# A change to a kernel

A Trainium2 kernel in Tile for eight cores. Each change is traced through the code before it is run; then its result is given, and at the end why.

## The inputs

From the reference program:

~~~python
kernel_name = 'mk_xattn_seq_d1_seqx_r4_088bf2'
~~~

The reference program's inputs, by name, type and shape, before any split over the cores:

~~~text
x: bfloat16 [8, 112, 320]
ctx_2048: bfloat16 [8, 375, 512]
fside_S_0: bfloat16 [112]
L0_xattn_W_q: bfloat16 [320, 320]
L0_xattn_W_k: bfloat16 [512, 320]
L0_xattn_W_v: bfloat16 [512, 320]
L0_xattn_W_k_ip: bfloat16 [512, 320]
L0_xattn_W_v_ip: bfloat16 [512, 320]
L0_xattn_W_out: bfloat16 [320, 320]
L0_xattn_b_out: bfloat16 [320]
~~~

## The kernel

This version passes the check below.

~~~python
import numpy as np
import ml_dtypes
from concourse import mybir
from concourse.libnrt import PhysicalAddress, get_dma_mask_from_physical, logical_to_physical_core_id
BF = mybir.dt.bfloat16
F32 = mybir.dt.float32
ACT = mybir.ActivationFunctionType
ALU = mybir.AluOpType
AX = mybir.AxisListType
ET = mybir.EngineType
S, C, T, E = 112, 320, 375, 512
H, DH, NT = 20, 16, 4
TX = T - NT
TP = 384
TCH = [(0, 128), (128, 128), (256, 115)]
TROW = [128, 128, 119]
COFF = [0, 128, 192]
CORES = ("core_a", "core_b", "hbm")
BANK = 2048
W4 = 4 * S
QP = W4 + 16
OP = 8 * S + 16
OCH = [(0, 0), (64, 64), (192, 0)]
G1H = 8
LO, HI = 1e-15, 1e15
IPLIM = 40.0
GC = 3 * H + H * NT
GOOD = int(np.float32(GC * S + 100).view(np.int32))
def input_shard_spec():
    return {"x": (CORES, None, None), "ctx_2048": (CORES, None, None)}
def _consts():
    m = np.zeros((128, 10), np.float32)
    p = np.arange(128)
    m[:, 0] = 0.25 * ((p // 16) % 2 == 0)
    m[:, 1] = 0.25 * ((p // 16) % 2 == 1)
    m[p, 2 + p // 16] = 1.0
    return m
def kernel(tc, ins, outs):
    nc = tc.nc
    x, ctx, fs = ins["x"], ins["ctx_2048"], ins["fside_S_0"]
    wq, wk, wv = ins["L0_xattn_W_q"], ins["L0_xattn_W_k"], ins["L0_xattn_W_v"]
    wki, wvi, wo, bo = (ins["L0_xattn_W_k_ip"], ins["L0_xattn_W_v_ip"],
                        ins["L0_xattn_W_out"], ins["L0_xattn_b_out"])
    out = outs[0]
    cst_d = nc.inline_tensor(_consts().astype(ml_dtypes.bfloat16), name="cst")
    V, A, P, M = nc.vector, nc.scalar, nc.gpsimd, nc.tensor
    with tc.sbuf_pool(name="sb", bufs=1) as sb, tc.psum_pool(name="ps", bufs=1) as ps:
        def st(shape, dt, name):
            return sb.tile(shape, dt, name=name)
        cnt = [0]
        def pt(bank, shape, dt=F32):
            cnt[0] += 1
            return ps.tile(shape, dt, name=f"ps{cnt[0]}", tag=f"ps{cnt[0]}", offset=bank * BANK)
        cst = st([128, 10], BF, "cst_s")
        hm = st([128, 2], F32, "hm")
        ident = st([128, 128], BF, "ident")
        cx = st([128, 3, E], BF, "cx")
        xs = st([S, C], BF, "xs")
        wqs = st([128, 3, TP], BF, "wqs")
        wos = st([128, 3, C], BF, "wos")
        wks = st([128, 4, TP], BF, "wks")
        wvs = st([128, 4, C], BF, "wvs")
        wkis = st([128, 4, C], BF, "wkis")
        wvis = st([128, 4, C], BF, "wvis")
        fss = st([S, 1], BF, "fss")
        bos = st([1, C], BF, "bos")
        warm = st([128, 512], BF, "warm")
        tiny = st([128, 1], F32, "tiny")
        textT = st([128, 4, TP], BF, "textT")
        xT = st([128, 3, S], BF, "xT")
        qB = st([128, 2, 3, S], BF, "qB")
        kT = st([128, 3, TP], BF, "kT")
        G = st([128, 3, T], BF, "G")
        VA = st([128, 3, H, DH + 1 + NT], BF, "VA")
        ones = st([128, 128], BF, "ones")
        eall = st([128, 3, 3, OP], BF, "eall")
        pall = st([128, 5, 3, QP], BF, "pall")
        kB = st([128, 3, 32], BF, "kB")
        vB = st([128, 3, 80], BF, "vB")
        ipn = st([128, NT], F32, "ipn")
        ipr = st([128, NT], F32, "ipr")
        ipp = st([128, 2, 3, NT], F32, "ipp")
        gw = [st([128, T - i * 128], BF, f"gw{i}") for i in range(2)]
        gm = st([S, GC], BF, "gm")
        cl = st([S, H, 4], F32, "cl")
        bad = st([1, 1], F32, "bad")
        cnts = st([1, GC], F32, "cnts")
        en = [st([S, T], BF, f"en{i}") for i in range(2)]
        mx = st([S, H], F32, "mx")
        ipsq = st([128, 4, NT], BF, "ipsq")
        cm = st([128, H], F32, "cm")
        ipa = st([S, H, NT], F32, "ipa")
        vw = [st([128, C], BF, f"vw{g}") for g in range(2)]
        txt = st([S, H, DH], BF, "txt")
        pip = [st([S, 128], BF, f"pip{g}") for g in range(2)]
        fsf = st([S, 1], F32, "fsf")
        txtT = st([128, 3, S], BF, "txtT")
        pipT = [st([128, S], BF, f"pipT{g}") for g in range(2)]
        mine = st([S, C], BF, "mine")
        r4 = lambda w: w[:, :].rearrange("(c p) f -> p c f", p=128)
        for i, q in ((0, nc.sync), (1, nc.scalar), (2, nc.sync)):
            n = TROW[i]
            q.dma_start(out=cx[0:n, i, :], in_=ctx[0, i * 128:i * 128 + n, :])
        nc.scalar.dma_start(out=wks[:, :, 0:C], in_=r4(wk))
        nc.sync.dma_start(out=xs[:], in_=x[0])
        nc.sync.dma_start(out=cst[:], in_=cst_d[:, :])
        nc.sync.dma_start(out=wqs[:, 0:2, 0:C], in_=wq[0:256, :].rearrange("(c p) f -> p c f", p=128))
        nc.sync.dma_start(out=wqs[64:128, 2, 0:C], in_=wq[256:320, :])
        nc.sync.dma_start(out=wvs[:], in_=r4(wv))
        nc.sync.dma_start(out=wkis[:], in_=r4(wki))
        nc.sync.dma_start(out=wvis[:], in_=r4(wvi))
        nc.sync.dma_start(out=wos[:, 0, :], in_=wo[0:128, :])
        nc.sync.dma_start(out=wos[64:128, 1, :], in_=wo[128:192, :])
        nc.sync.dma_start(out=wos[:, 2, :], in_=wo[192:320, :])
        nc.sync.dma_start(out=fss[:], in_=fs[:].unsqueeze(1))
        nc.sync.dma_start(out=bos[:], in_=bo[:].unsqueeze(0))
        V.memset(warm[:], 0.0)
        V.memset(tiny[:], 1.0)
        P.memset(ident[:], 1.0)
        P.affine_select(ident[:], ident[:], pattern=[[-1, 128]], compare_op=ALU.is_equal, fill=0.0,
                        base=0, channel_multiplier=1)
        P.memset(textT[:, :, T:TP], 0.0)
        for i in range(2):
            P.memset(gw[i][:, 0:128], 1.0)
            P.memset(gw[i][:, 128:TX - i * 128], 2.0)
            P.memset(gw[i][:, TX - i * 128:], 1.0)
        P.memset(wqs[0:64, 2, :], 0.0)
        P.memset(ones[:], 1.0)
        P.memset(cm[:], -0.5)
        P.tensor_copy(hm[:], cst[:, 0:2])
        P.tensor_copy(wqs[:, :, C:], wqs[:, :, 256:C])
        P.tensor_copy(wks[:, :, C:], wks[:, :, 256:C])
        P.memset(VA[:, :, :, DH:DH + 1], 1.0)
        P.memset(eall[:, 0:2, :, 8 * S:], 0.0)
        P.memset(eall[:, 2, :, W4:W4 + 16], 0.0)
        P.memset(vB[:], 0.0)
        P.memset(pall[:, :, :, W4:], 0.0)
        P.memset(wos[0:64, 1, :], 0.0)
        P.memset(pip[0][:], 0.0)
        P.memset(pip[1][:], 0.0)
        P.memset(vw[0][:], 0.0)
        P.memset(vw[1][:], 0.0)
        with tc.manual_schedule(engines={ET.PE, ET.Activation, ET.DVE}):
            A.preload_act_table_set("natural_log_exp_and_others")
            A.activation(tiny[:], tiny[:], ACT.Exp)
            wp = pt(7, [128, 512])
            for _ in range(5):
                M.matmul(wp[:], lhsT=warm[:, 0:128], rhs=warm[:], start=True, stop=True)
            for i in range(3):
                n = TROW[i]
                p = pt(i, [128, 4, 128], BF)
                for c in range(4):
                    M.transpose(p[:, c, 0:n], cx[0:n, i, c * 128:(c + 1) * 128], ident[0:n, 0:n])
                (A.copy if i == 1 else V.tensor_copy)(textT[:, :, i * 128:i * 128 + n], p[:, :, 0:n])
            M.matmul(wp[:], lhsT=warm[:, 0:128], rhs=warm[:], start=True, stop=True)
            def cols(w, c, j):
                return w[:, c, 128 * j:128 * j + 128]
            def kt(j, b):
                p = pt(b, [128, TP])
                for c in range(4):
                    M.matmul(p[:], lhsT=cols(wks, c, j), rhs=textT[:, c, :], start=c == 0, stop=c == 3)
                (V.tensor_copy if j else A.copy)(kT[:, j, :], p[:])
            def gram(i, b):
                o, n = TCH[i]
                p = pt(b, [128, T - o])
                for c in range(4):
                    M.matmul(p[0:n, :], lhsT=textT[:, c, o:o + n], rhs=textT[:, c, o:T], start=c == 0, stop=c == 3)
                if i < 2:
                    V.tensor_tensor(G[0:n, i, o:], p[0:n, :], gw[i][0:n, :], ALU.mult)
                else:
                    V.tensor_copy(G[0:n, i, o:], p[0:n, :])
            def ipnorm():
                n2p = pt(2, [128, NT])
                for c in range(4):
                    M.matmul(n2p[:], lhsT=ones[:], rhs=ipsq[:, c, :], start=c == 0, stop=c == 3)
                V.tensor_scalar(ipn[:], n2p[:], 1e-24, 4.0, ALU.max, ALU.mult)
                P.tensor_tensor(ipr[:], ipn[:], cm[:, 0:NT], ALU.pow)
            def rnd(o, i):
                tt = [0, 0, 1, 1] if (o, i) == (2, 0) else [i] * 4
                p = pt(0, [128, 4, 512])
                rr = range(2, 4) if (o, i) == (2, 2) else range(4)
                for r in rr:
                    M.matmul(p[:, r, 0:2 * S].rearrange("p (e s) -> p e s", e=2),
                             lhsT=kT[32 * r:32 * r + 32, o, tt[r] * 128:tt[r] * 128 + 128],
                             rhs=qB[32 * r:32 * r + 32, :, o, :], start=True, stop=True)
                n = TCH[i][1]
                if o < 2:
                    d = eall[0:n, o, i, 0:8 * S].rearrange("p (r f) -> p r f", r=4)
                elif i == 0:
                    d = eall[0:n, o, 0:2, 0:W4].rearrange("p i (r f) -> p i r f", r=2)
                else:
                    d = eall[0:n, o, i, 0:W4].rearrange("p (r f) -> p r f", r=2)
                v = p[0:n, rr[0]:, 0:2 * S]
                A.activation(d, v.rearrange("p (i r) f -> p i r f", i=2) if (o, i) == (2, 0) else v, ACT.Exp)
            def vproj(i, b):
                o, n = TCH[i]
                p = pt(b, [128, C])
                for c in range(4):
                    M.matmul(p[0:n, :], lhsT=textT[:, c, o:o + n], rhs=wvs[:, c, :], start=c == 0, stop=c == 3)
                V.tensor_copy(VA[0:n, i, :, 0:DH], p[0:n, :].rearrange("p (h d) -> p h d", h=H))
                P.tensor_tensor(VA[0:n, i, :, DH + 1:], G[0:n, i, TX:].unsqueeze(1).broadcast_to([n, H, NT]),
                                ipr[0:n, :].unsqueeze(1).broadcast_to([n, H, NT]), ALU.mult)
            def eT(q, i, n):
                b = (q % 2) * W4
                return eall[0:n, q // 2, i, b:b + W4]
            def y(q, jj):
                oj, nj = TCH[jj]
                p = pt(4 + jj, [128, W4])
                for i in range(jj + 1):
                    n = TCH[i][1]
                    M.matmul(p[0:nj, :], lhsT=G[0:n, i, oj:oj + nj], rhs=eT(q, i, n), start=i == 0, stop=i == jj)
                V.tensor_tensor(pall[0:nj, q, jj, 0:W4], eT(q, jj, nj), p[0:nj, :], ALU.mult)
            def av(q, a, a0):
                for h in range(4):
                    b = (q % 2) * W4 + h * S
                    for i in range(3):
                        n = TCH[i][1]
                        M.matmul(a[:, a0 + h, 0:21], lhsT=eall[0:n, q // 2, i, b:b + 128], rhs=VA[0:n, i, 4 * q + h, :], start=i == 0, stop=i == 2)
            def nn(q, a, a0, ii=(0, 1, 2)):
                for h in range(4):
                    for i in ii:
                        n = TCH[i][1]
                        M.matmul(a[:, a0 + h, 21:22], lhsT=pall[0:n, q, i, h * S:h * S + 128], rhs=ones[0:n, 0:1], start=i == 0, stop=i == 2)
            def ipproj():
                p = pt(7, [128, 2, 3, NT])
                for g, w in ((0, wkis), (1, wvis)):
                    for j in range(3):
                        o = OCH[j][0] if g else COFF[j]
                        for c in range(4):
                            M.matmul(p[:, g, j, :], lhsT=w[:, c, o:o + 128], rhs=textT[:, c, TX:T], start=c == 0, stop=c == 3)
                V.tensor_copy(ipp[:], p[:])
                for j in range(3):
                    for g in range(2):
                        lo = OCH[j][1] if g else 0
                        nh = (128 - lo) // 16
                        c0 = 4 * (OCH[j][0] + lo) // 16
                        d = vB[lo:128, j, c0:c0 + nh * NT] if g else kB[:, j, :]
                        h0 = 2 + lo // 16
                        P.tensor_tensor(
                            d.rearrange("p (h m) -> p h m", m=NT),
                            ipp[lo:128, g, j, :].unsqueeze(1).broadcast_to([128 - lo, nh, NT]),
                            cst[lo:128, h0:h0 + nh].unsqueeze(2).broadcast_to([128 - lo, nh, NT]), ALU.mult)
            def ipscore():
                p = pt(7, [S, H * NT])
                for j in range(3):
                    k0 = 16 if j == 2 else 0
                    for e in range(2):
                        M.matmul(p[:, 32 * j:32 * j + 32 - k0], lhsT=qB[:, e, j, :], rhs=kB[:, j, k0:], start=e == 0, stop=e == 1)
                V.tensor_copy(ipa[:].rearrange("p h m -> p (h m)"), p[:])
                V.tensor_scalar(cl[:], ipa[:], -IPLIM, IPLIM, ALU.max, ALU.min)
                V.tensor_tensor(gm[:, 3 * H:].rearrange("p (h m) -> p h m", m=NT), cl[:], ipa[:], ALU.is_equal)
            def vwmm(g, b):
                h0, nh = (0, G1H) if g == 0 else (G1H, H - G1H)
                p = pt(b, [128, C])
                for j in range(3):
                    M.matmul(p[0:nh * NT, :], lhsT=vB[:, j, h0 * NT:(h0 + nh) * NT], rhs=wos[:, j, :], start=j == 0, stop=j == 2)
                A.copy(vw[g][0:nh * NT, :], p[0:nh * NT, :])
            class Grp:
                def __init__(self, g, h0, nh, a, tag=""):
                    self.g, self.h0, self.nh, self.a = g, h0, nh, a
                    t = lambda name, shape: st(shape, F32, f"{name}{g}{tag}")
                    self.D, self.D2, self.L, self.y, self.dn = (t(k, [S, nh]) for k in ("D", "D2", "L", "y", "dn"))
                    self.cl = t("cl", [S, nh, 2])
                    self.sm = t("sm", [S, nh, NT])
                def bc(self, v):
                    return v.unsqueeze(2).broadcast_to([S, self.nh, NT])
                def dd(self):
                    V.tensor_copy(self.D[:], self.a[0:S, :, DH])
                def rd(self):
                    V.reciprocal(self.dn[:], self.D[:])
                    V.scalar_tensor_tensor(self.D2[:], self.D[:], 1e-24, self.D[:], ALU.mult, ALU.mult)
                def text(self):
                    V.tensor_tensor(txt[:, self.h0:self.h0 + self.nh, :], self.a[0:S, :, 0:DH],
                                    self.dn[:].unsqueeze(2).broadcast_to([S, self.nh, DH]), ALU.mult)
                def rsq(self, h0, nh):
                    A.activation(self.L[:, h0:h0 + nh], self.a[0:S, h0:h0 + nh, 21], ACT.Ln)
                    A.activation(self.y[:, h0:h0 + nh], self.L[:, h0:h0 + nh], ACT.Exp, scale=-0.5)
                def good(self):
                    v = self.a[0:S, :, DH:22:21 - DH]
                    g = gm[:, 3 * self.h0:3 * (self.h0 + self.nh)].rearrange("p (h k) -> p h k", k=3)
                    V.tensor_scalar(self.cl[:], v, LO, HI, ALU.max, ALU.min)
                    V.tensor_tensor(g[:, :, 0:2], self.cl[:], v, ALU.is_equal)
                    V.tensor_tensor(g[:, :, 2], self.cl[:, :, 1], self.D2[:], ALU.is_ge)
                def sem(self):
                    V.tensor_tensor(self.sm[:], self.a[0:S, :, 17:21], self.bc(self.y[:]), ALU.mult)
                def add(self):
                    V.tensor_tensor(self.sm[:], self.sm[:], ipa[:, self.h0:self.h0 + self.nh, :], ALU.add)
                    A.activation(self.sm[:], self.sm[:], ACT.Exp)
                def tot(self):
                    V.tensor_reduce(self.dn[:], self.sm[:], AX.X, ALU.add)
                def inv(self):
                    V.reciprocal(self.dn[:], self.dn[:])
                def prob(self):
                    V.scalar_tensor_tensor(pip[self.g][:, 0:self.nh * NT].rearrange("p (h m) -> p h m", m=NT),
                                           self.sm[:], fsf[:, 0:1], self.bc(self.dn[:]), ALU.mult, ALU.mult)
                def safe_y(self):
                    V.tensor_copy(self.D[:], self.a[0:S, :, DH])
                    V.reciprocal(self.dn[:], self.D[:])
                    V.tensor_tensor(self.L[:], self.a[0:S, :, 21], self.dn[:], ALU.mult)
                    V.tensor_tensor(self.L[:], self.L[:], self.dn[:], ALU.mult)
                    V.tensor_scalar(self.L[:], self.L[:], 1e-24, None, ALU.max)
                    P.tensor_tensor(self.y[:], self.L[:], cm[0:S, 0:self.nh], ALU.pow)
                    V.tensor_tensor(self.y[:], self.y[:], self.dn[:], ALU.mult)
                def safe_add(self):
                    V.tensor_tensor(self.sm[:], self.sm[:], ipa[:, self.h0:self.h0 + self.nh, :], ALU.add)
                    V.tensor_reduce(self.D2[:], self.sm[:], AX.X, ALU.max)
                    V.tensor_tensor(self.sm[:], self.sm[:], self.bc(self.D2[:]), ALU.subtract)
                    A.activation(self.sm[:], self.sm[:], ACT.Exp)
            tf = txt[:].rearrange("p h d -> p (h d)")
            def res(po):
                for k in range(2):
                    f = slice(160 * k, 160 * k + 160)
                    M.matmul(po[k][:], lhsT=ident[0:S, 0:S], rhs=xs[:, f], start=True, stop=False)
                    M.matmul(po[k][:], lhsT=ones[0:1, 0:S], rhs=bos[:, f], start=False, stop=False)
            def acc(po, l, r, stop=False):
                for k in range(2):
                    M.matmul(po[k][:], lhsT=l, rhs=r[:, 160 * k:160 * k + 160], start=False, stop=stop)
            def outT(b, src, dst, eng):
                p = pt(b, [128, len(src), S], BF)
                for j, t in enumerate(src):
                    M.transpose(p[:, j, :], t, ident[0:S, 0:S])
                for j, t in enumerate(dst):
                    eng(t, p[:, j, :])
            V.tensor_tensor(ipsq[:], textT[:, :, TX:T], textT[:, :, TX:T], ALU.mult)
            kt(0, 4)
            p = pt(3, [128, 3, S], BF)
            for j in range(3):
                M.transpose(p[:, j, :], xs[:, COFF[j]:COFF[j] + 128], ident[0:S, 0:S])
            V.tensor_copy(xT[:], p[:])
            gram(2, 5)
            ipnorm()
            q0 = pt(7, [128, S])
            q1 = pt(6, [128, 2, S])
            for j in range(3):
                for k in range(3):
                    M.matmul(q1[:, j - 1, :] if j else q0[:], lhsT=cols(wqs, k, j), rhs=xT[:, k, :],
                             start=k == 0, stop=k == 2)
            for e in range(2):
                V.tensor_scalar(qB[:, e, 0, :], q0[:], hm[:, e:e + 1], None, ALU.mult)
            for e in range(2):
                A.activation(qB[:, e, 1:3, :], q1[:], ACT.Copy, scale=hm[:, e:e + 1])
            gram(0, 4)
            rnd(0, 0)
            gram(1, 7)
            kt(1, 5)
            rnd(0, 1)
            vproj(0, 4)
            kt(2, 6)
            rnd(0, 2)
            vproj(1, 7)
            vproj(2, 5)
            rnd(1, 0)
            y(0, 0), y(0, 2)
            rnd(1, 1)
            ipproj()
            y(0, 1)
            rnd(1, 2)
            y(1, 0), y(1, 2)
            ipscore()
            rnd(2, 0)
            y(1, 1)
            a1 = pt(7, [128, G1H, 22])
            av(0, a1, 0)
            nn(0, a1, 0)
            rnd(2, 2)
            y(2, 0), y(2, 1)
            av(1, a1, 4)
            nn(1, a1, 4)
            g1 = Grp(0, 0, G1H, a1)
            g1.rsq(0, G1H)
            a2 = pt(0, [128, H - G1H, 22])
            g2 = Grp(1, G1H, H - G1H, a2)
            y(2, 2)
            g1.dd()
            g1.rd()
            av(2, a2, 0)
            y(3, 0), y(3, 1)
            nn(2, a2, 0)
            g1.text()
            g1.sem()
            g1.add()
            y(3, 2)
            av(3, a2, 4)
            av(4, a2, 8)
            y(4, 0)
            nn(3, a2, 4)
            g1.tot()
            g1.inv()
            y(4, 1)
            g2.rsq(0, 8)
            g2.dd()
            y(4, 2)
            vwmm(0, 1)
            vwmm(1, 2)
            nn(4, a2, 8)
            V.tensor_copy(fsf[:], fss[:])
            g1.prob()
            g2.rsq(8, 4)
            g2.rd()
            g2.sem()
            g2.text()
            g2.add()
            g2.good()
            g1.good()
            txtp = lambda: outT(4, [tf[:, 0:128], pip[0][:]], [txtT[:, 0, :], pipT[0][:]], A.copy)
            txtq = lambda: outT(5, [tf[:, 64:192], tf[:, 192:320]], [txtT[:, 1, :], txtT[:, 2, :]], A.copy)
            txtp()
            txtq()
            fp = pt(6, [1, GC])
            M.matmul(fp[:], lhsT=ones[0:S, 0:1], rhs=gm[:], start=True, stop=True)
            A.activation(cnts[:], fp[:], ACT.Copy, accum_out=bad[:])
            g2.tot()
            g2.inv()
            g2.prob()
            good = nc.values_load(bad[:].bitcast(mybir.dt.int32), engines=(ET.PE, ET.Activation, ET.DVE, ET.Pool))
            with tc.If(good < GOOD):
                k = 0
                for o in range(3):
                    for r in range(2 if o == 2 else 0, 4):
                        for e in range(2):
                            h = 16 + 2 * (r - 2) + e if o == 2 else 8 * o + 2 * r + e
                            x0 = (2 * (r - 2) + e if o == 2 else 2 * r + e) * S
                            k += 1
                            p = pt(1 + k % 2, [S, T])
                            M.matmul(p[:], lhsT=qB[32 * r:32 * r + 32, e, o, :], rhs=kT[32 * r:32 * r + 32, o, 0:T],
                                     start=True, stop=True)
                            V.tensor_reduce(mx[:, h:h + 1], p[:, 0:TX], AX.X, ALU.max)
                            V.tensor_scalar(mx[:, h:h + 1], mx[:, h:h + 1], -1.0, None, ALU.mult)
                            A.activation(en[k % 2][:], p[:], ACT.Exp, bias=mx[:, h:h + 1])
                            pT = pt(3, [128, 3, S], BF)
                            for i in range(3):
                                c, n = TCH[i]
                                M.transpose(pT[0:n, i, :], en[k % 2][:, c:c + n], ident[0:S, 0:S])
                                V.tensor_copy(eall[0:n, o, i, x0:x0 + S], pT[0:n, i, :])
                b1, b2 = pt(7, [128, G1H, 22]), pt(0, [128, H - G1H, 22])
                s1, s2 = Grp(0, 0, G1H, b1, "s"), Grp(1, G1H, H - G1H, b2, "s")
                for q in range(5):
                    for jj in range(3):
                        y(q, jj)
                    av(q, b2 if q > 1 else b1, 4 * q - (G1H if q > 1 else 0))
                    nn(q, b2 if q > 1 else b1, 4 * q - (G1H if q > 1 else 0))
                for g in (s1, s2):
                    g.safe_y()
                    g.text()
                    g.sem()
                    g.safe_add()
                    g.tot()
                    g.inv()
                    g.prob()
                txtp()
                txtq()
            po = [pt(k, [S, 160]) for k in (1, 3)]
            res(po)
            for j in range(3):
                acc(po, txtT[:, j, :], wos[:, j, :])
            acc(po, pipT[0][:], vw[0][:])
            outT(7, [pip[1][:]], [pipT[1][:]], V.tensor_copy)
            acc(po, pipT[1][:], vw[1][:], stop=True)
            A.copy(mine[:, 0:160], po[0][:])
            V.tensor_copy(mine[:, 160:320], po[1][:])
        every = st([S, 7, C], BF, "every")
        P.memset(every[:], 0.0)
        nc.scalar.dma_start(out=out[0], in_=mine[:])
        with tc.collective(replica_groups=[list(range(8))], shared_outs=[every[:]], sems=1) as cc:
            (recv,) = cc.sems
            for arm in tc.SwitchCoreId([ET.Pool]):
                me, node = arm.logical % 8, arm.node_id_4
                phys = [logical_to_physical_core_id(arm.logical - me + r, node) for r in range(8)]
                mask = [get_dma_mask_from_physical(f, phys[0]) for f in phys]
                if me:
                    root = PhysicalAddress.from_phys(phys[0], node_id=node)
                    cc.remote_dma(every[:, me - 1, :], mine[:], remote_sem=recv, pid=root.pnc, routing_id=root.rid,
                                  dma_engine_mask=mask[me])
                else:
                    cc.wait_entry_barrier(synchronizes=[every[:]])
                    cc.wait_inc(recv, sum(m.bit_count() for m in mask[1:]), acquire=[every[:]])
        nc.sync.dma_start(out=out[1:8].rearrange("b s c -> s b c"), in_=every[:])
~~~

## The check

Each version is built for the chip and then run in the instruction-level simulator with its race detector on. The run must end, and the outputs must be finite and agree with the reference within bounds. A version can fail by a data race, a semaphore race, a deadlock, NaN or inf, wrong values, a read of memory that it has not written, or a refusal by the build. The simulator fills memory that was never written with NaN and refuses most reads of bytes that still belong to an earlier tile. Tile gives a tile its slot at its first write; tiles of one tag take their slots in the order in which the code first writes them, while other ready work may be reordered; a deadlock over slots is found when the kernel is built.

## Change 1, to the kernel above

~~~diff
--- before.py
+++ after.py
@@ -97,6 +97,7 @@
         txtT = st([128, 3, S], BF, "txtT")
         pipT = [st([128, S], BF, f"pipT{g}") for g in range(2)]
         mine = st([S, C], BF, "mine")
+        safe = st([S, C], BF, "safe")
         r4 = lambda w: w[:, :].rearrange("(c p) f -> p c f", p=128)
         for i, q in ((0, nc.sync), (1, nc.scalar), (2, nc.sync)):
             n = TROW[i]
@@ -412,6 +413,17 @@
             g2.tot()
             g2.inv()
             g2.prob()
+            po = [pt(k, [S, 160]) for k in (1, 3)]
+            def proj():
+                res(po)
+                for j in range(3):
+                    acc(po, txtT[:, j, :], wos[:, j, :])
+                acc(po, pipT[0][:], vw[0][:])
+                outT(7, [pip[1][:]], [pipT[1][:]], V.tensor_copy)
+                acc(po, pipT[1][:], vw[1][:], stop=True)
+            proj()
+            A.copy(mine[:, 0:160], po[0][:])
+            V.tensor_copy(mine[:, 160:320], po[1][:])
             good = nc.values_load(bad[:].bitcast(mybir.dt.int32), engines=(ET.PE, ET.Activation, ET.DVE, ET.Pool))
             with tc.If(good < GOOD):
                 k = 0
@@ -449,18 +461,13 @@
                     g.prob()
                 txtp()
                 txtq()
-            po = [pt(k, [S, 160]) for k in (1, 3)]
-            res(po)
-            for j in range(3):
-                acc(po, txtT[:, j, :], wos[:, j, :])
-            acc(po, pipT[0][:], vw[0][:])
-            outT(7, [pip[1][:]], [pipT[1][:]], V.tensor_copy)
-            acc(po, pipT[1][:], vw[1][:], stop=True)
-            A.copy(mine[:, 0:160], po[0][:])
-            V.tensor_copy(mine[:, 160:320], po[1][:])
+                proj()
+                for k in range(2):
+                    V.tensor_copy(safe[:, 160 * k:160 * k + 160], po[k][:])
+                P.tensor_copy(mine[:], safe[:])
         every = st([S, 7, C], BF, "every")
         P.memset(every[:], 0.0)
-        nc.scalar.dma_start(out=out[0], in_=mine[:])
+        nc.sync.dma_start(out=out[0], in_=mine[:])
         with tc.collective(replica_groups=[list(range(8))], shared_outs=[every[:]], sems=1) as cc:
             (recv,) = cc.sems
             for arm in tc.SwitchCoreId([ET.Pool]):
~~~

### Trace

1. The diff, hunk by hunk.
 - Hunk 1 adds `safe`, an SBUF tile [112, 320] bf16, 640 bytes per partition.
 - Hunk 2 moves `po = [pt(k, [S, 160]) for k in (1, 3)]` ahead of `values_load`, defines `proj()`, calls it, and writes both halves of `mine`. It touches PSUM banks 1, 3 and 7, `pipT[1]` and `mine`.
 - Hunk 3 removes the projection after the `If`. Inside the `If`, after `txtp()` and `txtq()`, it calls `proj()` again, copies `po` to `safe`, then `safe` to `mine` on GpSimd. The `out[0]` DMA moves from the scalar queue to sync.

2. `safe`: is it written before it is read? The loop `for k in range(2)` writes columns 0:160 and then 160:320 on all 112 partitions. `P.tensor_copy(mine[:], safe[:])` reads exactly those. GpSimd touches SBUF only here, so the PSUM ban in the Trainium skill's page on PSUM is respected: VectorE does the PSUM reads. `safe` grows SBUF by 640 bytes and closes.

3. `mine`: who writes before the DMAs? The fast path writes both halves outside the `If`, so it is filled whether or not the branch is taken. The branch overwrites it whole. Tile tracks the write-after-write from ScalarE and VectorE to GpSimd and the later DMA reads. The queue change for `out[0]` has the same source and destination; sync then issues `out[1:8]`, a disjoint DRAM region. Closed.

4. The first `proj()`: are banks 1, 3 and 7 free there?
 - Bank 1 was last used by `vwmm(0, 1)`, read by `A.copy(vw[0]...)`. That reader precedes the call.
 - Bank 3 was last held by the `xT` transpose tile or, for its four-bank span from bank 0, by `rnd(2, 2)`: `p = pt(0, [128, 4, 512])` is four 2 KiB banks, 0 to 3. Its Exp read precedes as well.
 - Bank 7 held `a1`. Its last reader is `g1.good()`, which precedes `proj()`. `outT(7, ...)` then takes a new tile there.
 The operands `txtT`, `pipT[0]`, `vw` and `pip[1]` all have writers above (`txtp`, `txtq`, `vwmm`, `g2.prob`). The fast projection itself closes.

5. Accumulation in `po`: `res` uses `start=True` on the first matmul of each half, later ones `start=False`, and each half has its own bank, so one group's start cannot clear the other's bits. The second `proj()` starts with `start=True` too, so its arithmetic would start afresh.

6. Now the lifetime of the two `po` tiles. They are made once, by one `pt` call each: unique tags, offsets 1*2048 and 3*2048. First write: `res(po)` before the `If`. Their accessors are the first `proj()`, the copies to `mine`, then, inside the `If`, the second `proj()` and the copies to `safe`. The release of a tile depends on all of its accessors, so the release of `po` stands after `V.tensor_copy(safe[:, 160 * k:...], po[k][:])`.

7. What lies between, in code order, inside the `If`?
 - First trip, o=0, r=0, e=0: `k` becomes 1, `p = pt(1 + k % 2, [S, T])` is bank 2, 375 fp32 = 1500 bytes. Not bank 1. The matmul writes it, the max and Exp follow.
 - Same trip: `pT = pt(3, [128, 3, S], BF)` is bank 3, 672 bytes, a new tile under a new tag at the bytes of `po[1]` (160 fp32 = 640 bytes at the same offset). `M.transpose(pT[0:n, 0, :], ...)` is its first write.
 - Second trip, k=2: `pt(1, [S, T])` is bank 1, on the bytes of `po[0]`.
 - Last trip, k=20: bank 1 and bank 3 again. Odd trips such as k=11 use bank 2 and bank 3.
 Also `b2 = pt(0, [128, 12, 22])` is 1056 bytes in bank 0, and `y` uses banks 4 to 6; neither overlaps `po`.

8. Does `pT` get its place? It needs the bytes of `po[1]` released. `po[1]` is released only after the second `proj()` and the copy to `safe`. That `proj()` reads `txtT`, which `txtp()` and `txtq()` rewrite from `txt`, computed from `b1` and `b2`, computed from `eall`, filled by `V.tensor_copy(eall[0:n, o, i, x0:x0 + S], pT[0:n, i, :])`. So the accessor that would free bank 3 stands behind the tile that waits for it. Order is no escape: PE, Activation and DVE are under `tc.manual_schedule`, so PE's transpose into `pT` precedes the second `res(po)` in its stream. The cycle is `pT` first write -> release of `po[1]` -> second `proj()` -> `pT`.

9. Could the branch being skipped at run time dissolve it? Slots are given when the kernel is scheduled, and both the `If` body and the fast path are laid out then, whatever `good` turns out to be. Before the change `po` was created after the `If`, so every `pT` and `p` had been finished first; that ordering left with the removed block. The same cycle holds for bank 1 at k=2.

10. Remaining places. The second `outT(7, ...)` makes a fresh tile after `b1`'s last use in `g.text` and `g.sem`, so bank 7 closes. The name `po` in the closure is bound once and `proj` finds it. The other new tiles inside the branch carry fresh names ("s" tag), unchanged.

11. Weighing. Steps 2 to 5 and 10 close. Step 8 is a wait on itself that every schedule contains and that the build meets while assigning slots, before any data is computed. Were overlapping fixed-offset tiles not held back by release, the alternative would be the second `po` access touching bytes owned by a later tile, a weaker possibility. The forecast is a deadlock over PSUM slots, found at build.

Verdict before the run: it deadlocks (chance of passing: 6 in 100).

### Result

The version deadlocked.

~~~text
concourse.bass_interp.DeadlockException: Deadlock detected!
Tile ps54_682 (needed by I-683, InstMatmult from kernel.py::445) is waiting for a slot of tag 'ps54' (without tag= or offset=, a tile's tag is its name) of pool 'ps' (bufs=1); live tiles on the bytes of that tag's free slots: ps51_650.
If tiles on the same bytes must be live at the same time, give one of them other bytes, for example with offset= or a larger ring window.
Core 0, ins I-684, InstTensorCopy from kernel.py::446 deadlocked waiting for instruction I-683, InstMatmult from kernel.py::445 to complete in instruction I-684
Core 0, ins I-685, InstMatmult from kernel.py::445 deadlocked waiting for instruction I-684, InstTensorCopy from kernel.py::446 to complete in instruction I-685
Core 0, ins I-685, InstMatmult from kernel.py::445 deadlocked waiting for instruction I-683, InstMatmult from kernel.py::445 to start in instruction I-685
Core 0, ins I-686, InstTensorCopy from kernel.py::446 deadlocked waiting for instruction I-685, InstMatmult from kernel.py::445 to complete in instruction I-686
Core 0, ins I-686, InstTensorCopy from kernel.py::446 deadlocked waiting for instruction I-684, InstTensorCopy from kernel.py::446 to start in instruction I-686
Core 0, ins I-687, InstMatmult from kernel.py::445 deadlocked waiting for instruction I-684, InstTensorCopy from kernel.py::446 to complete in instruction I-687
Core 0, ins I-687, InstMatmult from kernel.py::445 deadlocked waiting for instruction I-685, InstMatmult from kernel.py::445 to start in instruction I-687
Core 0, ins I-688, InstTensorCopy from kernel.py::446 deadlocked waiting for instruction I-684, InstTensorCopy fr
~~~

## Trying a fix

Step 8 found it: the alternating transposes and copies of lines 445 and 446 identify `ps54` as bank 3's `pT`, and `ps51` as `po[1]`, held for the branch's `proj()`. The message is cut. Each projection needs its own tiles, which also mends bank 1.

~~~diff
--- before.py
+++ after.py
@@ -414,6 +414,6 @@
             g2.inv()
             g2.prob()
-            po = [pt(k, [S, 160]) for k in (1, 3)]
             def proj():
+                po = [pt(k, [S, 160]) for k in (1, 3)]
                 res(po)
                 for j in range(3):
@@ -422,5 +422,6 @@
                 outT(7, [pip[1][:]], [pipT[1][:]], V.tensor_copy)
                 acc(po, pipT[1][:], vw[1][:], stop=True)
-            proj()
+                return po
+            po = proj()
             A.copy(mine[:, 0:160], po[0][:])
             V.tensor_copy(mine[:, 160:320], po[1][:])
@@ -462,5 +463,5 @@
                 txtp()
                 txtq()
-                proj()
+                po = proj()
                 for k in range(2):
                     V.tensor_copy(safe[:, 160 * k:160 * k + 160], po[k][:])
~~~

The first pair now ends with the copies to `mine`, before the branch takes banks 1 and 3; the second pair follows the last `p` and `pT`. Both stay within their banks, and `b2` occupies only bank 0. Bank 7 passes from `a1` to the transpose, then `b1`, then the second transpose. A remaining risk is the ordering of the conditional GpSimd write of `mine` before the DMAs, which Tile should track. Passing is likely. Chance of passing: 88 in 100.

The patched version passed the check.

The run confirms that the build now finds a slot for every tile and that the outputs agree in the simulator; the patched version was not run on a chip. It does not show whether the fallback branch was taken. The patch cures the fault for the check: each projection writes its own pair of tiles on the same banks. The early projection, `safe` and the queue change all stay, so nothing is given up.

## Why change 1 failed

A tile is released only after all its accessors, and a later tile placed on overlapping bytes waits for that release; the message shows this by naming a live tile on the bytes of the slot. Before the change `po` was first written after the `If`, so the loop's tiles on banks 1 and 3 were finished by then.

On a chip. The build stops while the instructions are being ordered, so no program exists and nothing reaches a chip.

The trace in hindsight. The forecast was right, and steps 6 to 8 decided it. The result settles step 11's doubt whether an overlapping fixed-offset tile would be held back: the message shows the wait. Steps 7 to 9 also put bank 1 at `k=2` in the same position; the stop came before that, so it was not run as a separate failure. The patched version is free of that cycle too, since `po[0]` is likewise created per call.

To carry over. When a helper that uses tiles is called a second time, check where its tiles are created: if the second call uses the same tiles again, every tile first written on overlapping bytes between the two calls waits for their last use in the second call, and that is a deadlock where this use, by data or by engine order, must come after the waiting tile.
